# A change to a kernel

A Trainium2 kernel in raw Bass. Each change is traced through the code before it is run; then its result is given, and at the end why.

## The inputs

The reference program's inputs, by name, type and shape:

~~~text
x: float32 [625, 512]
src: int32 [20625]
dst: int32 [20625]
L0_gnn_t0: float32 [1]
L0_gnn_mw1_0: float32 [512, 1024]
L0_gnn_mb1_0: float32 [1024]
L0_gnn_mlg_0: float32 [1024]
L0_gnn_mlb_0: float32 [1024]
L0_gnn_mw2_0: float32 [1024, 512]
L0_gnn_mb2_0: float32 [512]
L0_gnn_t1: float32 [1]
L0_gnn_mw1_1: float32 [512, 1024]
L0_gnn_mb1_1: float32 [1024]
L0_gnn_mlg_1: float32 [1024]
L0_gnn_mlb_1: float32 [1024]
L0_gnn_mw2_1: float32 [1024, 512]
L0_gnn_mb2_1: float32 [512]
L0_gnn_t2: float32 [1]
L0_gnn_mw1_2: float32 [512, 1024]
L0_gnn_mb1_2: float32 [1024]
L0_gnn_mlg_2: float32 [1024]
L0_gnn_mlb_2: float32 [1024]
L0_gnn_mw2_2: float32 [1024, 512]
L0_gnn_mb2_2: float32 [512]
L0_gnn_lng_1: float32 [512]
L0_gnn_lnb_1: float32 [512]
L0_gnn_lng_2: float32 [512]
L0_gnn_lnb_2: float32 [512]
L0_gnn_cw: float32 [1536, 512]
L0_gnn_cb: float32 [512]
L0_mix_Wq: float32 [512, 512]
L0_mix_bq: float32 [512]
L0_mix_Wk: float32 [512, 512]
L0_mix_bk: float32 [512]
L0_mix_Wv: float32 [512, 512]
L0_mix_bv: float32 [512]
L0_mix_Wp: float32 [512, 512]
L0_mix_bp: float32 [512]
L0_mix_gamma_q: float32 [1]
L0_mix_beta_q: float32 [1]
L0_mix_gamma_k: float32 [1]
L0_mix_beta_k: float32 [1]
L0_mix_qG1: float32 [64, 64]
L0_mix_qG2: float32 [64, 64]
L0_mix_kG1: float32 [64, 64]
L0_mix_kG2: float32 [64, 64]
L0_ffn_router_w: float32 [64, 512]
L0_ffn_bias: float32 [64]
L0_ffn_shared_w_gate: float32 [2, 256, 512]
L0_ffn_shared_w_up: float32 [2, 256, 512]
L0_ffn_shared_w_down: float32 [2, 512, 256]
L0_ffn_w_gate: float32 [64, 256, 512]
L0_ffn_w_up: float32 [64, 256, 512]
L0_ffn_w_down: float32 [64, 512, 256]
~~~

## The kernel

This version passes the check below. Parts that the changes do not touch are left out, as marked.

~~~python
from contextlib import ExitStack
import concourse.bass as bass
from concourse import mybir
F32 = mybir.dt.float32
F32R = mybir.dt.float32r
BF16 = mybir.dt.bfloat16
F16 = mybir.dt.float16
I32 = mybir.dt.int32
ACT = mybir.ActivationFunctionType
ALU = mybir.AluOpType
AX = mybir.AxisListType
RMAX = bass.bass_isa.ReduceOp.max
N = 625
T = 125
NT = N // T
D = 512
H = 1024
P = 128
KD = D // P
KH = H // P
TP = N + 1
HALVES = [(0, 314), (314, 312)]
NL = 3
EDGES = 20625
CH = EDGES // T
# ... lines 26 to 31 stand in the diff
CAP = int(N * TOPK * 2.0 / E)
WE = KD * 2 * F + (F // P) * D
WA = KD * 2 * F
FAR = 200.0
# ... lines 36 to 43 left out
AGG_BANK = [0, 2, 6, 0, 2]
# ... lines 45 to 50 left out
def gps_kernel(nc, x, src, dst, cols, rows, w1, w2, cw, wmix, gmix, router, rbias, shared, experts, out):
    xn2 = nc.dram_tensor("xn2_scratch", (N, D), F32, kind="Internal").ap()
    yrow = nc.dram_tensor("yrow_scratch", (N * WIDE, D), F32, kind="Internal").ap()
    with ExitStack() as ctx:
        base = [16512]
        def sb(name, shape, dt, at=None):
            size = {F32: 4, F32R: 4, I32: 4, BF16: 2, F16: 2}[dt]
            for s in shape[1:]:
                size *= s
            if at is None:
                at = base[0]
                base[0] += -(-size // 32) * 32
                assert base[0] <= 229344, (name, base[0])
            return nc.alloc_sbuf_tensor_at(name, shape, dt, offset=at)
        def cut(o, n):
            return slice(o, o + n)
        sems = {}
        def S(name):
            if name not in sems:
                sems[name] = ctx.enter_context(nc.semaphore(name))
            return sems[name]
        RG_WORDS = 5008 + 8192 + 4096 + 10240 + 6250
        rg_at = base[0]
        RG = sb("split_operands", [P, RG_WORDS], F32R)
        o_xt, o_w1, o_cw, o_e, o_at = 0, 5008, 13200, 17296, 27536
        def rg(o, *dims, p=P):
            n = 1
            for q in dims:
                n *= q
            v = RG[0:p, o:o + n]
            if len(dims) == 2:
                v = v.rearrange("p (a b) -> p a b", a=dims[0])
            if len(dims) == 3:
                v = v.rearrange("p (a b c) -> p a b c", a=dims[0], b=dims[1])
            return v
        def pair(o, *dims, p=P):
# ... lines 87 to 89 left out
            return rg(o, *dims, p=p), rg(o + n, *dims, p=p)
# ... lines 91 to 95 left out
        W1 = pair(o_w1, KD, H)
        CW = pair(o_cw, KD, D)
        W2 = pair(o_e, KH, D)
        EX = pair(o_e, NT, D, p=T)
# ... lines 100 to 105 stand in the diff
        QT = KT
        PK = pair(o_w1, NT, D, p=T)
        PQ = pair(o_e, KD, TP)
        OT = pair(o_w1, KD, TP)
        KV = pair(o_w1 + 5120, KD, 256)
        GM = pair(o_w1 + 7168, 4, P)
        XF = pair(o_at, KD, N)
        RW = sb("router_weights", [P, KD, E], F32, at=rg_at + 4 * (o_at + 5000))
        SG = [pair(o_w1 + 6144 * s, KD, 2 * F) for s in range(2)]
        SD = [pair(o_w1 + 6144 * s + 4096, 2, D) for s in range(2)]
        ST = pair(o_at + 5256, 2 * T)
        ring_at = [17296, 17296 + WE, 17296 + 2 * WE, 5008, 5008 + WE, 17296 + 3 * WE]
        RING = [sb(f"expert_weights{r}", [P, WE], F32, at=rg_at + 4 * o) for r, o in enumerate(ring_at)]
        GU_lo = [sb(f"gate_up_lo{r}", [P, WA], F32R, at=rg_at + 4 * o) for r, o in enumerate(ring_at)]
        GU_hi = [rg(o_xt + WA * i, WA) for i in range(2)]
        XO = sb("x_out", [T, NT, D], F32)
        XC = sb("x_cur", [T, NT, D], F32)
        fg_at = base[0]
        FG = sb("work", [P, 13312], F32)
        def fg(o, *dims, p=P):
            n = 1
            for q in dims:
                n *= q
            v = FG[0:p, o:o + n]
            if len(dims) == 2:
                v = v.rearrange("p (a b) -> p a b", a=dims[0])
            if len(dims) == 3:
                v = v.rearrange("p (a b c) -> p a b c", a=dims[0], b=dims[1])
            return v
        HN = fg(0, NT, D, p=T)
        STG = [fg(2560 + 2048 * i, 2048) for i in range(2)]
        BC1_all = fg(6656, H)
        BC2_all, BCG_all, BCB_all = [fg(7680 + 512 * i, D) for i in range(3)]
        BC1, BC2, BCG, BCB = [v[0:T] for v in (BC1_all, BC2_all, BCG_all, BCB_all)]
        YY = [fg(9216 + 1024 * i, H, p=T) for i in range(2)]
        RR = fg(11264, 8 * T)
        EE = [fg(11264 + 512 * i, D, p=T) for i in range(2)]
        EE_first = [fg(9728 + 1024 * i, D, p=T) for i in range(2)]
        EP = [fg(12288 + 512 * i, D, p=T) for i in range(2)]
        LN = fg(12288, D, p=T)
        LN2 = fg(12800, D, p=T)
        DEN = [LN, LN2]
        MT = [fg(9216 + 1024 * i, 512) for i in range(2)]
        MT2 = [fg(9728 + 1024 * i, 512) for i in range(2)]
        MT3 = [fg(11264 + 512 * i, 512) for i in range(2)]
        PREP = sb("adjacency_prep", [P, 2154], F32, at=rg_at + 4 * (o_at + 4096))
        iota_i = PREP[0:T, 0:N + 1].bitcast(I32)
        gidx_i = PREP[0:1, cut(626, 2 * CH)].rearrange("p (a b) -> p a b", a=2).bitcast(I32)
# ... lines 154 to 156 left out
        los, his = [fg(2560 + 700 * i, NT - 1, CH, p=1) for i in range(2)]
        gsteps = fg(3960, NT, NG, p=1)
        srcf, dst_neg = [fg(4130 + 2 * CH * i, 2 * CH, p=T) for i in range(2)]
        iota_h = FG[0:T, 4790:4790 + 313].bitcast(F16)
        steps = FG[0:T, 5104:5104 + 313].bitcast(F16)
        one_hot_src = FG[0:T, 6656:6656 + G * 313].bitcast(BF16).rearrange("p (g n) -> p g n", g=G)
        step_dst = FG[0:T, 8224:8224 + G * 63].bitcast(BF16).rearrange("p (g n) -> p g n", g=G)
        srci = fg(8544, CH, p=T).bitcast(I32)
        dsti = fg(8712, CH, p=T).bitcast(I32)
        adj = FG[0:T, cut(9216, 2 * N)].rearrange("p (i s n) -> p i s n", i=2, s=NT)
        cum = [fg(o, NT, T + 1, p=T) for o in (5418, 10466)]
        zero_b = FG[0:T, 8880:9136].bitcast(BF16)
        MRP, KEY = [fg(320 * i, NT, E, p=T) for i in range(2)]
        ones_e = fg(640, E, p=T)
        SHO = [fg(1024 + 512 * i, D, p=T) for i in range(2)]
        KEYT = fg(5632, N, p=E)
        TBL = fg(6272, 120, p=E)
        LOG, MSK, KRK = [fg(9240 + 320 * i, NT, E, p=T) for i in range(3)]
        GATK = fg(12320, NT, TOPK, p=T)
        PICK = fg(4096, NT, E, p=T)
# ... lines 177 to 182 stand in the diff
        OS = [fg(0 + 512 * i, D, p=CAP) for i in range(4)]
        YL = [rg(o, NT, D, p=T).bitcast(F32) for o in (11152, 11152 + NT * D, 29584)] + [XC] + [
            rg(ring_at[r], NT, D, p=T).bitcast(F32) for r in (4, 5)]
        ident = sb("ident", [P, P], F32)
        colp = sb("colp", [P, NW], F32)
        gb = sb("gb", [P, 8], F32)
        mhalf = sb("mhalf", [T, NT], F32)
        tiny = sb("tiny", [T, 1], F32)
        zero_c = sb("zero_c", [T, 1], F32)
        one_c = sb("one_c", [T, 1], F32)
        stats = sb("stats", [T, NT, 2, 6], F32)
        mv = sb("mv", [T, NT, 2], F32)
        rstd = sb("rstd", [T, NT], F32)
        st_m = sb("st_m", [T, 2, 6], F32)
        mv_m = sb("mv_m", [T, 4], F32)
        st_o = sb("st_o", [T, 1, 6], F32)
        mv_o = sb("mv_o", [T, 4], F32)
        zmx = sb("zmx", [T, NT + 3], F32)
        lohi = sb("lohi", [1, 3, NT], F32)
        lohi_i = sb("lohi_i", [1, 3, NT], I32)
        ones_b = sb("ones_b", [T, P], BF16)
        tok_i = sb("tok_i", [CAP, E], I32)
        row_i = sb("row_i", [CAP, E], I32)
        RBC_all = sb("router_bias", [P, E], F32)
        RBC = RBC_all[0:T]
        nid_i = sb("nid_i", [T, NT], I32)
        nid = sb("nid", [T, NT], F32)
        r8 = sb("r8", [T, NT, 8], F32)
        rsm = sb("rsm", [T, 4, NT], F32)
        rden = sb("rden", [T, 8], F32)
        ps = ctx.enter_context(nc.psum_tensor("ps", [P, 8, 512], F32))
        pe, dve, act, pool, sp = nc.tensor, nc.vector, nc.scalar, nc.gpsimd, nc.sync
        def f(ap):
            return ap.bitcast(F32)
        TOKENS = ((0, 112), (112, 13))
        def by_rows(dst, src, name, queues):
            for (p0, pn), q in zip(TOKENS, queues):
                q.dma_start(dst[p0:p0 + pn], src[p0:p0 + pn]).then_inc(S(name), 16)
        def mm3(o, a, b, start, stop):
# ... lines 222 to 227 stand in the diff
            return v[0:T, :].rearrange("p (c n) -> p c n", c=KD)
        def two_banks(b):
            return ps[0:T, b:b + 2, :].rearrange("p b (c a n) -> p (b c) a n", c=2, a=2)
        def phi_k_banks(t):
# ... lines 232 to 245 left out
        A_ = slice(None)
# ... lines 247 to 257 left out
        def g1(ins):
            gstep[0] += 1
            ins.then_inc(S("pool_step"), 1)
            pool.wait_ge(S("pool_step"), gstep[0])
# ... lines 262 to 268 left out
        for n, m, w in (("wv", 2, WMA), ("wk", 1, WMB)):
            for k in range(2):
                piece(f"{n}{k}", wmv[m][:, 2 * k:2 * k + 2, :], sub(w, A_, cut(2 * k, 2), A_))
# ... lines 272 to 274 left out
        for L in range(NL):
            gone = ("mix_out_ps", NT) if L == 0 else ("w1_ps", 2 * NT * L)
            for k in range(2):
                piece(f"w1_{L}{k}", w1v[L][:, 2 * k:2 * k + 2, :], sub(W1, A_, cut(2 * k, 2), A_), gone)
# ... lines 279 to 293 left out
        def split_hi(name):
# ... lines 295 to 299 left out
            act.activation(plan[i][2][0], staged(i), ACT.Copy).then_inc(S("weight_hi"), 1)
        def split_lo(name, q):
# ... lines 302 to 305 left out
            q.tensor_tensor(plan[i][2][1], staged(i), f(plan[i][2][0]), ALU.subtract).then_inc(S("weight_lo"), 1)
# ... lines 307 to 336 left out
        def _(eng):
# ... lines 338 to 362 left out
                load(n)
            sp.dma_start(RBC_all[:], rbias.partition_broadcast(P)).then_inc(S("rbias_in"), 16)
            sp.wait_ge(S("vector_consts"), 1)
            for q in range(NT):
                sp.dma_start(yrow.rearrange("(q p k) (h n) -> q p (k h) n", p=T, k=WIDE, h=2)[q][:, 0:2 * TOPK, :],
                             zero_b.bitcast(F32).unsqueeze(1).to_broadcast([T, 2 * TOPK, D // 2])).then_inc(S("scratch_clear"), 16)
            sp.wait_ge(S("adj_diff"), NT)
            r = 3 * D
            for L in range(NL):
                for n in (f"w1_{L}0", f"w1_{L}1"):
                    load(n)
                if L:
                    sp.wait_ge(S("x_next"), NT * L)
                sp.dma_start(BC1_all, rows[r:r + H].partition_broadcast(P)).then_inc(S("rows_in"), 16)
# ... lines 377 to 386 left out
            sp.wait_ge(S("agg_ps"), NT * NL)
# ... lines 388 to 438 left out
        def _(eng):
            g1(pool.memset(ident[:], 0.0))
            pool.affine_select(out=ident[:], in_=ident[:], compare_op=ALU.not_equal, fill=1.0, base=0,
                               pattern=[[-1, P]], channel_multiplier=1).then_inc(S("pool_consts"), 1)
            g1(pool.memset(mhalf[:], -0.5))
            pool.iota(iota_i, pattern=[[1, N + 1]], base=0, channel_multiplier=0).then_inc(S("iota"), 1)
            pool.iota(gidx_i, pattern=[[int(FAR) + 1, 2], [1, CH]], base=-int(FAR), channel_multiplier=0).then_inc(S("iota"), 1)
            pool.iota(nid_i[:], pattern=[[T, NT]], base=0, channel_multiplier=1).then_inc(S("iota"), 1)
            pool.memset(f(XT[0][:, :, N:TP]), 0.0)
            pool.memset(f(XT[1][:, :, N:TP]), 0.0)
# ... lines 449 to 468 left out
            pool.wait_ge(S("in_norm"), NT)
            pool.wait_ge(S("pk_lo"), PKU + 8)
            g1(pool.tensor_tensor(BC2, BC2, BC1[:, D:H], ALU.add))
            for t in range(NT):
# ... lines 473 to 478 stand in the diff
                def mlp_rstd(i):
                    n = NT * L + i
                    rsqrt(mv_m[:, 2:3], mv_m[:, 1:2], 1, "mlp_var", n + 1, "mlp_rstd")
                    pool.wait_ge(S("mlp_rstd"), n + 1)
                    g1(pool.tensor_tensor(mv_m[:, 3:4], mv_m[:, 0:1], mv_m[:, 2:3], ALU.mult))
                    pool.tensor_tensor(mv_m[:, 3:4], zero_c[:], mv_m[:, 3:4], ALU.subtract).then_inc(S("mlp_nmr"), 1)
# ... lines 485 to 487 left out
                def add_x(d):
                    pool.wait_ge(S("quot"), NT * L + d + 1)
                    pool.tensor_tensor(HN[:, d, :], HN[:, d, :], XC[:, d, :], ALU.add).then_inc(S("h"), 1)
# ... lines 491 to 529 left out
            def shared_add(n):
                t = n % NT
                pool.wait_ge(S("shared_sb"), n + 1)
                pool.tensor_tensor(XO[:, t, :], XO[:, t, :], SHO[n % 2], ALU.add).then_inc(S("shared_add"), 1)
# ... lines 534 to 568 left out
        def _(eng):
# ... lines 570 to 572 left out
            def tr_hi(t):
                act.wait_ge(S("xt_tr"), t + 1)
                act.activation(XT[0][:, :, cut(t * T, T)], ps[:, t % 2, 0:KD * T].rearrange("p (k n) -> p k n", k=KD),
                               ACT.Copy).then_inc(S("xt_hi"), 1)
            def v_hi(t):
                act.wait_ge(S("v_sb"), t + 1)
                act.activation(values(VV[0], t), by_pair(MT[t % 2]), ACT.Copy).then_inc(S("v_hi"), 1)
# ... lines 580 to 596 left out
            def proj_sb(u):
                q = u >= 8
                h, c = divmod(u % 8, KD)
                n0, nn = HALVES[h]
# ... lines 601 to 606 left out
            def proj_hi(u):
                h, c = divmod(u % 8, KD)
                n0, nn = HALVES[h]
# ... lines 610 to 612 left out
                act.activation(KT[0][:, c, cut(n0, nn)], MT2[u % 2][:, 0:nn], ACT.Copy).then_inc(S("kt_hi"), 1)
# ... lines 614 to 616 left out
            def pk_scale(t):
# ... lines 618 to 620 left out
                act.activation(by_pair(MT[t % 2]), phi_k_banks(t)[:, :, 0, :], ACT.Copy, scale=0.125).then_inc(S("pk_a"), 1)
            def pk_square(t):
                act.wait_ge(S("pk_ab"), t + 1)
                a1(act.activation(MT3[t % 2][0:T, :], MT3[t % 2][0:T, :], ACT.Square))
                act.activation(PK[0][:, t, :], MT3[t % 2][0:T, :], ACT.Copy).then_inc(S("pk_hi"), 1)
            def pq_scale(u):
                nn = HALVES[u // KD][1]
# ... lines 628 to 630 left out
                act.activation(MT[u % 2][:, 0:nn], ps[:, 2 + u % 2, 0:nn], ACT.Copy, scale=0.125).then_inc(S("pk_a"), 1)
            def pq_square(u):
                h, c = divmod(u, KD)
                n0, nn = HALVES[h]
                act.wait_ge(S("pk_ab"), PKU + u + 1)
                a1(act.activation(MT3[u % 2][:, 0:nn], MT3[u % 2][:, 0:nn], ACT.Square))
                act.activation(PQ[0][:, c, cut(n0, nn)], MT3[u % 2][:, 0:nn], ACT.Copy).then_inc(S("pk_hi"), 1)
# ... lines 638 to 664 left out
            for h in range(2):
                last = act.activation(kv_block(KV[0], h), kv_part(h), ACT.Copy)
# ... lines 667 to 680 left out
            def attn_hi(t):
                act.wait_ge(S("xt_tr"), NT + t + 1)
                act.activation(OT[0][:, :, cut(t * T, T)], ps[:, t % 2, 0:KD * T].rearrange("p (k n) -> p k n", k=KD),
                               ACT.Copy).then_inc(S("xt_hi"), 1)
            def exponential(L, s):
                n = NT * L + s
                if s >= 2:
                    act.wait_ge(S("e_lo"), n - 1)
                act.activation(exp_at(L, s), HN[:, s, :], ACT.Exp, scale=colp[0:T, cut(COL_S + 4 + L, 1)],
                               bias=zmx[:, NT + 2:NT + 3]).then_inc(S("exp"), 1)
            def weighted_hi(L, s):
                act.wait_ge(S("em"), NT * L + s + 1)
                act.activation(EM[0][:, s, :], EP[s % 2], ACT.Copy).then_inc(S("em_hi"), 1)
            def exponential_hi(L, s):
                act.wait_ge(S("exp"), NT * L + s + 1)
                act.activation(EX[0][:, s, :], exp_at(L, s), ACT.Copy).then_inc(S("e_hi"), 1)
            def adj_copy(j):
# ... lines 698 to 703 stand in the diff
            def adj_to_hi(j):
                act.wait_ge(S("adj_diff"), j + 1)
                act.activation(AT_hi[:, :, cut(j * T, T)], adj[:, j % 2, :, :], ACT.Copy).then_inc(S("adj_hi"), 1)
            for t in range(3):
# ... lines 708 to 740 left out
            for L in range(NL):
                if L:
                    act.wait_ge(S("zmax_neg"), L + 1)
                for s in range(0 if L else 2, NT + 1):
                    if s < NT:
                        exponential(L, s)
                    if s >= 1 and (L or s > 2):
# ... lines 748 to 753 stand in the diff
                    n = NT * L + d
                    act.wait_ge(S("agg_ps"), n + 1)
                    if d >= 2:
                        act.wait_ge(S("quot"), n - 1)
                    act.activation(DEN[d % 2], ps[0:T, AGG_BANK[d], :], ACT.Identity, bias=tiny[:]).then_inc(S("den"), 1)
                def h_hi(i):
                    act.wait_ge(S("h_tr"), NT * L + i + 1)
                    act.activation(HT[i % 2][0], ps[:, 4, 0:4 * T], ACT.Copy).then_inc(S("ht_hi"), 1)
# ... lines 762 to 774 left out
                def r_hi(i):
# ... lines 776 to 780 left out
                    for h in range(2):
                        act.wait_ge(S("relu"), 2 * n + h + 1)
                        act.activation(RT[i % 2][0][:, cut(500 * h, 500)], RR[:, cut(500 * h, 500)], ACT.Copy).then_inc(S("r_hi"), 1)
                def xi_hi(i):
                    act.wait_ge(S("x_tr"), NT * L + i + 1)
                    act.activation(XI[i][0], ps[:, 6, 0:4 * T], ACT.Copy).then_inc(S("xi_hi"), 1)
# ... lines 787 to 812 left out
            def fin_hi(t):
                act.wait_ge(S("xt_tr"), 2 * NT + t + 1)
                act.activation(XF[0][:, :, cut(t * T, T)], ps[:, FT_BANK[t], 0:KD * T].rearrange("p (k n) -> p k n", k=KD),
                               ACT.Copy).then_inc(S("xt_hi"), 1)
# ... lines 817 to 829 left out
            def shared_hi(n):
                act.wait_ge(S("ht_ps"), n + 1)
                act.activation(ST[0], ps[:, 6, 0:2 * T], ACT.Copy).then_inc(S("s_t_hi"), 1)
            def shared_out(n):
# ... lines 834 to 836 left out
                act.activation(SHO[n % 2], ps[0:T, SD_BANK[n % 2], :], ACT.Copy, scale=0.5).then_inc(S("shared_sb"), 1)
            def gate_up_hi(e):
# ... lines 839 to 841 left out
                act.activation(GU_hi[e % 2], RING[e % RINGS][:, 0:WA], ACT.Copy).then_inc(S("weight_hi"), 1)
            def xe_hi(e):
                act.wait_ge(S("xe_ps"), e + 1)
                act.wait_ge(S("gu_ps"), NSH + e - 1)
                act.activation(XE[e % 2][0], ps[:, e % 2, 0:KD * CAP], ACT.Copy).then_inc(S("xe_hi"), 1)
# ... lines 847 to 850 left out
            def scale(e):
# ... lines 852 to 856 left out
                act.activation(OS[e % 4], ps[0:CAP, 6 + e % 2, 0:D], ACT.Copy).then_inc(S("scaled"), 1)
# ... lines 858 to 864 left out
            for v, b, n in ((KEYT[:, 0:4 * T], 1, 4), (KEYT[:, 4 * T:N], 0, 1)):
                act.wait_ge(S("key_ps"), NT)
                act.activation(v, ps[0:E, b, 0:n * T], ACT.Copy, scale=-1.0).then_inc(S("key_sb"), 1)
# ... lines 868 to 892 left out
        def _(eng):
            def row_var(t):
                v1(dve.bn_stats(stats[:, t, 0, :], XO[:, t, :]))
                v1(dve.bn_aggr(mv[:, t, :], stats[:, t, 0, :]))
                dve.tensor_scalar(mv[:, t, 1:2], mv[:, t, 1:2], 1e-5, None, ALU.add).then_inc(S("in_var"), 1)
            def row_norm(t):
                dve.wait_ge(S("in_rstd"), max(t, 1))
                dve.tensor_scalar(XC[:, t, :], XO[:, t, :], mv[:, t, 0:1], rstd[:, cut(t, 1)],
                                  ALU.subtract, ALU.mult).then_inc(S("in_norm"), 1)
            def tr_lo(t):
                dve.wait_ge(S("xt_hi"), t + 1)
                dve.tensor_tensor(XT[1][:, :, cut(t * T, T)], ps[:, t % 2, 0:KD * T].rearrange("p (k n) -> p k n", k=KD),
                                  f(XT[0][:, :, cut(t * T, T)]), ALU.subtract).then_inc(S("xt_lo"), 1)
            def v_sum(t):
# ... lines 907 to 909 left out
                dve.tensor_tensor(MT[t % 2][0:T, :], ps[0:T, 2 + t % 2, :], BC1[:, 0:D], ALU.add).then_inc(S("v_sb"), 1)
            def v_low(t):
                dve.wait_ge(S("v_hi"), t + 1)
                dve.tensor_tensor(values(VV[1], t), by_pair(MT[t % 2]), f(values(VV[0], t)), ALU.subtract).then_inc(S("v_lo"), 1)
# ... lines 914 to 922 left out
            dve.sem_inc(S("one_hot_free"), G)
# ... lines 924 to 927 left out
            dve.wait_ge(S("iota"), 3)
# ... lines 929 to 936 left out
            dve.tensor_scalar(mv[:, 0:2, 1], mv[:, 0:2, 1], 1e-5, None, ALU.add).then_inc(S("in_var"), 1)
# ... lines 938 to 958 left out
            dve.tensor_scalar(gb[:, 4:8], colp[:, COL_BK:COL_BK + 4], colp[:, COL_S + 2:COL_S + 3], colp[:, COL_S + 3:COL_S + 4],
                              ALU.mult, ALU.add).then_inc(S("gb"), 1)
# ... lines 961 to 970 left out
            def proj_lo(u):
                h, c = divmod(u % 8, KD)
                n0, nn = HALVES[h]
                dve.wait_ge(S("kt_hi"), u + 1)
                dve.tensor_tensor(KT[1][:, c, cut(n0, nn)], MT2[u % 2][:, 0:nn], f(KT[0][:, c, cut(n0, nn)]),
                                  ALU.subtract).then_inc(S("kt_lo"), 1)
# ... lines 977 to 981 left out
            def pk_low(t):
                dve.wait_ge(S("pk_hi"), t + 1)
                dve.tensor_tensor(PK[1][:, t, :], MT3[t % 2][0:T, :], f(PK[0][:, t, :]), ALU.subtract).then_inc(S("pk_lo"), 1)
            def pq_mul(u):
                nn = HALVES[u // KD][1]
                dve.wait_ge(S("pk_a"), PKU + u + 1)
                dve.wait_ge(S("pk_lo"), PKU + u - 1)
                dve.tensor_tensor(MT3[u % 2][:, 0:nn], ps[:, u % 2, 0:nn], MT[u % 2][:, 0:nn], ALU.mult).then_inc(S("pk_ab"), 1)
            def pq_low(u):
                h, c = divmod(u, KD)
                n0, nn = HALVES[h]
                dve.wait_ge(S("pk_hi"), PKU + u + 1)
                dve.tensor_tensor(PQ[1][:, c, cut(n0, nn)], MT3[u % 2][:, 0:nn], f(PQ[0][:, c, cut(n0, nn)]),
                                  ALU.subtract).then_inc(S("pk_lo"), 1)
# ... lines 996 to 1057 left out
            def zmax_neg(L):
                dve.wait_ge(S("zmax_all"), L + 1)
                dve.tensor_scalar(zmx[:, NT + 2:NT + 3], zmx[:, NT + 1:NT + 2], -1.0, LIFT, ALU.mult, ALU.add).then_inc(S("zmax_neg"), 1)
# ... lines 1061 to 1080 left out
            def weighted_lo(L, s):
                dve.wait_ge(S("em_hi"), NT * L + s + 1)
                dve.tensor_tensor(EM[1][:, s, :], EP[s % 2], f(EM[0][:, s, :]), ALU.subtract).then_inc(S("em_lo"), 1)
            def exponential_lo(L, s):
                dve.wait_ge(S("e_hi"), NT * L + s + 1)
                dve.tensor_tensor(EX[1][:, s, :], exp_at(L, s), f(EX[0][:, s, :]), ALU.subtract).then_inc(S("e_lo"), 1)
            def mix_add(t):
                dve.wait_ge(S("mix_out_ps"), t + 1)
                dve.wait_ge(S("x_rows"), t + 1)
                dve.tensor_tensor(XO[:, t, :], XO[:, t, :], ps[0:T, 2 + t % 2, :], ALU.add).then_inc(S("mix_out_add"), 1)
            for t in range(NT + 1):
                if t < NT:
# ... lines 1093 to 1103 left out
                    dve.sem_inc(S("attn"), 1)
                if t == 0:
                    pq_low(7)
                if t >= 1:
                    dve.wait_ge(S("xt_hi"), NT + t)
                    dve.tensor_tensor(OT[1][:, :, cut((t - 1) * T, T)], ps[:, (t - 1) % 2, 0:KD * T].rearrange("p (k n) -> p k n", k=KD),
                                      f(OT[0][:, :, cut((t - 1) * T, T)]), ALU.subtract).then_inc(S("xt_lo"), 1)
# ... lines 1111 to 1118 left out
            def adj_difference(j):
                dve.wait_ge(S("adj_sb"), j + 1)
                if j >= 2:
                    dve.wait_ge(S("adj_lo"), j - 1)
                dve.tensor_tensor(adj[:, j % 2, :, :], cum[j % 2][:, :, 1:T + 1], cum[j % 2][:, :, 0:T],
                                  ALU.subtract).then_inc(S("adj_diff"), 1)
            def adj_low(j):
                dve.wait_ge(S("adj_hi"), j + 1)
                dve.tensor_tensor(AT_lo[:, :, cut(j * T, T)], adj[:, j % 2, :, :], f(AT_hi[:, :, cut(j * T, T)]),
                                  ALU.subtract).then_inc(S("adj_lo"), 1)
            def source_one_hots(group, lo):
                for i in range(G):
                    dve.wait_ge(S("one_hot_free"), group * G + i + 1)
                    dve.tensor_scalar(one_hot_src[:, i, :], iota_h, srcf[:, bass.ds(lo + i, 1)], None,
                                      ALU.is_equal).then_inc(S("one_hot"), 1)
# ... lines 1134 to 1149 left out
                    adj_difference(j - 1)
                if j >= 2:
                    adj_low(j - 2)
            adj_difference(NT - 1)
# ... lines 1154 to 1159 stand in the diff
            for L in range(NL):
                if L:
# ... lines 1162 to 1167 stand in the diff
                        weighted_lo(L, s - 1)
                    if s < NT:
                        exponential_lo(L, s)
# ... lines 1171 to 1177 stand in the diff
                    dve.wait_ge(S("den"), n + 1)
                    v1(dve.reciprocal(DEN[d % 2], DEN[d % 2]))
                    dve.tensor_tensor(HN[:, d, :], ps[0:T, AGG_BANK[d] + 1, :], DEN[d % 2], ALU.mult).then_inc(S("quot"), 1)
                def h_lo(i):
                    dve.wait_ge(S("ht_hi"), NT * L + i + 1)
                    dve.tensor_tensor(HT[i % 2][1], ps[:, 4, 0:4 * T], f(HT[i % 2][0]), ALU.subtract).then_inc(S("ht_lo"), 1)
                def y_half(i, h):
# ... lines 1185 to 1189 left out
                    dve.tensor_tensor(YY[i % 2][:, cut(D * h, D)], ps[0:T, h, :], BC1[:, cut(D * h, D)], ALU.add).then_inc(S("y_sb"), 1)
                    dve.wait_ge(S("y_sb"), 2 * n + h + 1)
                    last = dve.bn_stats(st_m[:, h, :], YY[i % 2][:, cut(D * h, D)])
                    if h:
# ... lines 1194 to 1197 left out
                        dve.tensor_scalar(mv_m[:, 1:2], mv_m[:, 1:2], 1e-5, None, ALU.add).then_inc(S("mlp_var"), 1)
                def x_stats(t):
                    n = NT * L + t
                    dve.wait_ge(S("w2_ps"), n + 1)
                    dve.tensor_tensor(LN if L else XC[:, t, :], ps[0:T, W2_BANK[t], :], BC2, ALU.add).then_inc(S("w2_sb"), 1)
                    dve.wait_ge(S("w2_sb"), n + 1)
                    if L:
                        v1(dve.bn_stats(st_o[:, 0, :], LN))
                        v1(dve.bn_aggr(mv_o[:, 0:2], st_o[:, 0, :]))
                        dve.tensor_scalar(mv_o[:, 1:2], mv_o[:, 1:2], 1e-5, None, ALU.add).then_inc(S("out_var"), 1)
                def x_new(t):
                    if L:
                        dve.wait_ge(S("out_rstd"), NT * (L - 1) + t + 1)
                        v1(dve.scalar_tensor_tensor(out=LN, in0=LN, scalar=mv_o[:, 0:1], in1=BCG, op0=ALU.subtract, op1=ALU.mult))
                        v1(dve.scalar_tensor_tensor(out=LN2, in0=LN, scalar=mv_o[:, 2:3], in1=BCB, op0=ALU.mult, op1=ALU.add))
                        v1(dve.scalar_tensor_tensor(out=XC[:, t, :], in0=LN2, scalar=0.0, in1=XC[:, t, :], op0=ALU.max, op1=ALU.add))
                    dve.sem_inc(S("x_next"), 1)
                    if L + 1 < NL:
                        message(L + 1, t)
                def r_lo(i, h):
                    dve.wait_ge(S("r_hi"), 2 * (NT * L + i) + h + 1)
                    dve.tensor_tensor(RT[i % 2][1][:, cut(500 * h, 500)], RR[:, cut(500 * h, 500)], f(RT[i % 2][0][:, cut(500 * h, 500)]),
                                      ALU.subtract).then_inc(S("r_lo"), 1)
                def fin_stats(t):
                    dve.wait_ge(S("cw_add"), NT * (NL - 1) + t + 1)
                    v1(dve.bn_stats(stats[:, t, 0, :], XO[:, t, :]))
                    v1(dve.bn_aggr(mv[:, t, :], stats[:, t, 0, :]))
                    dve.tensor_scalar(mv[:, t, 1:2], mv[:, t, 1:2], 1e-5, None, ALU.add).then_inc(S("fin_var"), 1)
                def fin_norm(t):
                    dve.wait_ge(S("fin_rstd"), t + 1)
                    dve.tensor_scalar(XC[:, t, :], XO[:, t, :], mv[:, t, 0:1], rstd[:, cut(t, 1)],
                                      ALU.subtract, ALU.mult).then_inc(S("fin_norm"), 1)
# ... lines 1230 to 1276 left out
            def fin_lo(t):
                dve.wait_ge(S("xt_hi"), 2 * NT + t + 1)
                dve.tensor_tensor(XF[1][:, :, cut(t * T, T)], ps[:, FT_BANK[t], 0:KD * T].rearrange("p (k n) -> p k n", k=KD),
                                  f(XF[0][:, :, cut(t * T, T)]), ALU.subtract).then_inc(S("xt_lo"), 1)
            def choose(t):
# ... lines 1282 to 1289 left out
                dve.scalar_tensor_tensor(out=KEY[:, t, :], in0=KRK[:, t, :], scalar=nid[:, cut(t, 1)], in1=MSK[:, t, :],
                                         op0=ALU.add, op1=ALU.mult).then_inc(S("key"), 1)
            def shared_lo(n):
                dve.wait_ge(S("s_t_hi"), n + 1)
                dve.tensor_tensor(ST[1], ps[:, 6, 0:2 * T], f(ST[0]), ALU.subtract).then_inc(S("s_t_lo"), 1)
# ... lines 1295 to 1343 left out
            for n in range(1, NSH - 1):
                for part in range(2):
                    if part:
                        shared_lo(n)
                    if taken < 15:
                        take_eight(taken)
                        taken += 1
                        if taken == 15:
                            dve.sem_inc(S("table_sb"), 1)
# ... lines 1353 to 1355 left out
            dve.tensor_scalar(row_i[:], ps[0:CAP, 5, 0:E], -float(WIDE * WIDE), FIRST * WIDE, ALU.mult, ALU.add).then_inc(S("tables"), 1)
            def gate_up_lo(e):
                dve.wait_ge(S("weight_hi"), len(plan) + e + 1)
                dve.tensor_tensor(GU_lo[e % RINGS][:], RING[e % RINGS][:, 0:WA], f(GU_hi[e % 2]), ALU.subtract).then_inc(S("weight_lo"), 1)
            def xe_lo(e):
                dve.wait_ge(S("xe_hi"), e + 1)
                dve.tensor_tensor(XE[e % 2][1], ps[:, e % 2, 0:KD * CAP], f(XE[e % 2][0]), ALU.subtract).then_inc(S("xe_lo"), 1)
# ... lines 1363 to 1416 left out
        def _(eng):
# ... lines 1418 to 1435 left out
            def proj(u):
                w = WMA if u >= 8 else WMB
                h, c = divmod(u % 8, KD)
                n0, nn = HALVES[h]
# ... lines 1440 to 1465 left out
            def phi_q(u):
                h, c = divmod(u, KD)
                n0, nn = HALVES[h]
# ... lines 1469 to 1474 left out
                mm3(ps[:, u % 2, 0:nn], sub(GM, A_, 1, A_), sub(QT, A_, c, cut(n0, nn)), True, True).then_inc(S("pk_ps"), 1)
# ... lines 1476 to 1559 left out
            for j in range(NT):
                groups, before = counts[j], befores[j]
                if j >= 2:
                    pe.wait_ge(S("adj_sb"), j - 1)
                elif j:
                    pe.wait_ge(S("mix_out_add"), NT)
                count(before, first=True)
                with pe.Fori(1, groups) as q:
                    count(before + q)
                count(before + groups, last_of_tile=True)
# ... lines 1570 to 1580 stand in the diff
                    if n >= 1:
                        pe.wait_ge(S("ht_lo"), n)
                    for k in range(KD):
                        last = pe.transpose(ps[:, 4, cut(k * T, T)], HN[:, i, cut(k * P, P)], ident[0:T, 0:T])
                    last.then_inc(S("h_tr"), 1)
                def times_w1(i):
# ... lines 1587 to 1590 left out
                    for b in range(2):
                        if i:
                            pe.wait_ge(S("y_sb"), 2 * (n - 1) + b + 1)
                        for k in range(KD):
                            last = mm3(ps[0:T, b, :], sub(HT[i % 2], A_, cut(k * T, T)), sub(W1, A_, k, cut(b * D, D)), k == 0, k == KD - 1)
# ... lines 1596 to 1606 left out
                def times_w2(i):
                    n = NT * L + i
                    if n >= 1:
                        pe.wait_ge(S("w2_sb"), n)
                    for k in range(KH):
                        if k % 4 == 0:
                            pe.wait_ge(S("r_lo"), 2 * n + k // 4 + 1)
                        last = mm3(ps[0:T, W2_BANK[i], :], sub(RT[i % 2], A_, cut(k * T, T)), sub(W2, A_, k, A_), k == 0, k == KH - 1)
# ... lines 1615 to 1623 left out
                def times_cw(i):
                    n = NT * L + i
                    pe.wait_ge(S("xi_lo"), n + 1)
                    if n >= 1:
                        pe.wait_ge(S("cw_add"), n if CW_BANK[i] == 7 and i < 4 else n - 1)
                    for k in range(KD):
                        last = mm3(ps[0:T, CW_BANK[i], :], sub(XI[i], A_, cut(k * T, T)), sub(CW, A_, k, A_), k == 0, k == KD - 1)
# ... lines 1631 to 1633 left out
                first = [(0, 0), (0, 1), (1, 0), (1, 1), (2, 0), (2, 1), (3, 0), (4, 0), (3, 1), (4, 1)]
                if not L:
                    first = [(0, 1), (0, 0), (1, 1), (1, 0), (2, 1), (2, 0), (3, 0), (4, 0), (3, 1), (4, 1)]
                for s, d in first:
# ... lines 1638 to 1656 stand in the diff
                times_w1(1)
                h_tr(3)
                y_transpose(0)
                times_w1(2)
# ... lines 1661 to 1696 left out
            def route(t):
                pe.wait_ge(S("xt_lo"), 2 * NT + t + 1)
                if t == 0:
                    pe.wait_ge(S("rw_in"), 48)
                    pe.wait_ge(S("w2_sb"), NT * NL - 1)
                elif t == 1:
                    pe.wait_ge(S("w2_sb"), NT * NL)
# ... lines 1704 to 1726 left out
            def shared_down(n):
# ... lines 1728 to 1733 left out
                else:
                    pe.wait_ge(S("cw_add"), NT * NL)
# ... lines 1736 to 1836 left out
    for L in range(1, NL):
# ... lines 1838 to 1857 left out
~~~

## The check

Each version is built for the chip and then run in the instruction-level simulator with its race detector on. The run must end, and the outputs must be finite and agree with the reference within bounds. A version can fail by a data race, a semaphore race, a deadlock, NaN or inf, wrong values, a read of memory that it has not written, or a refusal by the build. The simulator fills memory that was never written with NaN and refuses most reads of bytes that still belong to an earlier tile. The race detector takes semaphore waits and drains, with what follows from them, as order. Queue order serves between TensorE's matmuls and transposes, except in the row-tile case below; on another engine it does not order a compute instruction's write after an earlier compute instruction's read, whatever the distance. It also counts as data races, when nothing orders them, two engines on one PSUM bank and 32-partition quadrant, reads included; two matmuls from different row tiles of one tiling mode into one bank and quadrant; and two Pool instructions in which different Q7 cores both read or both write the same 16 partitions, the cores being counted from each operand's start partition. A wait on an engine's compute instruction covers its earlier compute instructions. Most reads of SBUF or PSUM bytes last written under another tensor's name are refused, padding included.

## Change 1, to the kernel above

~~~diff
--- before.py
+++ after.py
@@ -26,6 +26,11 @@
 G = 5
 NG = CH // G
 MIN_GROUPS = 2
+MANY = 2048
+SLOTS = EDGES // (MANY + 1)
+PICKED = NT * SLOTS
+MARK = 512
+REST_HALVES = [(0, 314), (313, 312)]
 E = 64
 F = 256
 TOPK = 6
@@ -100,6 +105,8 @@
         EM = pair(o_e + 5120, NT, D, p=T)
         AT_hi = rg(o_at, NT, N, p=T)
         AT_lo = rg(o_at + 3125, NT, N, p=T)
+        REST = rg(o_at + 3125, N, p=PICKED)
+        SEL_rest = rg(o_at + 3752, NT, PICKED, p=T)
         WMA, WMB = pair(o_cw, KD, D), pair(o_at, KD, D)
         VV = pair(o_e, NT, KD * 130, p=T)
         KT = pair(o_e + 5200, KD, TP)
@@ -177,6 +184,15 @@
         SIL = [fg(7720 + 256 * i, F, p=P) for i in range(2)]
         HG = [fg(8232 + 256 * i, F, p=P) for i in range(2)]
         HTF = [fg(8744 + 256 * i, 2 * CAP) for i in range(2)]
+        before_tile = FG[0:T, 8544:8544 + 63].bitcast(BF16)
+        SELP = sb("selected", [T, PICKED * NT], F32R, at=fg_at + 4 * 8608)
+        SEL_first = SELP[:].rearrange("p (s r) -> p s r", s=NT)
+        many = FG[0:T, 8860:8863].bitcast(BF16)
+        degree, degree_tile = [fg(8864 + 6 * i, NT, p=T) for i in range(2)]
+        slot = fg(11096, PICKED, p=T)
+        slot_i = fg(11160, PICKED, p=T).bitcast(I32)
+        ESP = sb("selected_rows", [PICKED, 2 * D], F32R, at=fg_at + 4 * 10240)
+        ES = ESP[:].rearrange("p (a n) -> p a n", a=2)
         XEP = sb("expert_x", [P, 4 * KD * CAP], F32R, at=fg_at + 4 * 5632)
         XE = [[XEP[:, cut(KD * CAP * (2 * i + part), KD * CAP)] for part in range(2)] for i in range(2)]
         XG = [fg((10216, 2048)[i // 4] + 512 * (i % 4), D, p=CAP) for i in range(AHEAD)]
@@ -222,6 +238,9 @@
             pe.matmul(o, a[1], b[0], start=start, stop=False)
             pe.matmul(o, a[0], b[1], start=False, stop=False)
             return pe.matmul(o, a[0], b[0], start=False, stop=stop)
+        def mm2(o, a, b, start, stop):
+            pe.matmul(o, a, b[1], start=start, stop=False)
+            return pe.matmul(o, a, b[0], start=False, stop=stop)
         def sub(p, *ix):
             return (p[0][ix], p[1][ix])
         def by_pair(v):
@@ -473,6 +492,22 @@
                 pool.tensor_tensor(XO[:, t, :], XO[:, t, :], BC2, ALU.add).then_inc(S("x_rows"), 1)
             def fin_rstd(t):
                 rsqrt(rstd[:, cut(t, 1)], mv[:, t, 1:2], 1, "fin_var", t + 1, "fin_rstd")
+            pool.wait_ge(S("ranges"), 1)
+            g1(pool.memset(before_tile, 1.0))
+            g1(pool.affine_select(out=before_tile, in_=before_tile, compare_op=ALU.is_gt, fill=0.0, base=0,
+                                  pattern=[[1, T + 1]], channel_multiplier=-1))
+            g1(pool.affine_select(out=before_tile, in_=before_tile, compare_op=ALU.not_equal, fill=float(MARK), base=0,
+                                  pattern=[[1, T + 1]], channel_multiplier=-1))
+            pool.wait_ge(S("e_lo"), 2)
+            g1(pool.iota(slot_i, pattern=[[1, PICKED]], base=MARK, channel_multiplier=0))
+            pool.tensor_copy(slot, slot_i)
+            for j in range(NT):
+                pool.wait_ge(S("adj_sb"), j + 1)
+                g1(pool.tensor_tensor(degree_tile if j else degree, cum[j % 2][:, :, T], cum[j % 2][:, :, 0], ALU.subtract))
+                pool.sem_inc(S("degree"), 1)
+                if j:
+                    g1(pool.tensor_tensor(degree, degree, degree_tile, ALU.add))
+            pool.tensor_scalar(many[:, 0:NT], degree, float(MANY), None, ALU.is_gt).then_inc(S("many"), 1)
             for L in range(NL):
                 if L:
                     zmax_all(L)
@@ -698,6 +733,7 @@
                 act.wait_ge(S("one_hot_free"), (befores[j] + counts[j] + 1) * G + G)
                 if j >= 2:
                     act.wait_ge(S("adj_diff"), j - 1)
+                    act.wait_ge(S("degree"), j - 1)
                 act.activation(cum[j % 2][:, 0:4, :], ps[0:T, 2 * (j % 2), 0:4 * (T + 1)].rearrange("p (s n) -> p s n", s=4),
                                ACT.Copy, scale=0.5)
                 act.activation(cum[j % 2][:, 4, :], ps[0:T, 2 * (j % 2) + 1, 0:T + 1], ACT.Copy, scale=0.5).then_inc(S("adj_sb"), 1)
@@ -748,6 +784,18 @@
                         weighted_hi(L, s - 1)
                     if s < NT:
                         exponential_hi(L, s)
+                act.wait_ge(S("picked_ps"), L + 1)
+                if not L:
+                    act.wait_ge(S("adj_lo"), NT)
+                for i in range(2):
+                    last = act.activation(ES[:, i, :], ps[0:PICKED, 4 + i, :], ACT.Copy)
+                last.then_inc(S("picked"), 1)
+                if not L:
+                    act.wait_ge(S("rest_ps"), 1)
+                    for h, (n0, nn) in enumerate(REST_HALVES):
+                        last = act.activation(REST[:, cut(n0, nn)], ps[0:PICKED, 6 + h, 0:nn], ACT.Copy)
+                    last.then_inc(S("rest"), 1)
+                    act.activation(SEL_rest, f(SEL_first), ACT.Copy).then_inc(S("rest"), 1)
                 for nme in (f"w1_{L}0", f"w1_{L}1"):
                     split_hi(nme)
                 def denominator(d):
@@ -1154,6 +1202,11 @@
             def cw_add(L, t):
                 dve.wait_ge(S("cw_ps"), NT * L + t + 1)
                 dve.tensor_tensor(XO[:, t, :], XO[:, t, :], ps[0:T, CW_BANK[t], :], ALU.add).then_inc(S("cw_add"), 1)
+            def select():
+                dve.wait_ge(S("rank_ps"), 1)
+                for s in range(NT):
+                    last = dve.tensor_scalar(SEL_first[:, s, :], slot, float(-SLOTS * s), ps[0:T, 5, s:s + 1], ALU.add, ALU.is_equal)
+                last.then_inc(S("select"), 1)
             def xi_lo(L, i):
                 dve.wait_ge(S("xi_hi"), NT * L + i + 1)
                 dve.tensor_tensor(XI[i][1], ps[:, 6, 0:4 * T], f(XI[i][0]), ALU.subtract).then_inc(S("xi_lo"), 1)
@@ -1162,6 +1215,11 @@
                     zmax_neg(L)
                     xi_lo(L - 1, NT - 1)
                 for s in range(0 if L else 2, NT + 1):
+                    if s == 3:
+                        if L:
+                            cw_add(L - 1, NT - 2)
+                        else:
+                            select()
                     if s < NT:
                         exp_times_message(L, s)
                     if s >= 1 and (L or s > 2):
@@ -1171,7 +1229,6 @@
                     if not L and s >= NT - 1:
                         adj_low(s - 1)
                 if L:
-                    cw_add(L - 1, NT - 2)
                     cw_add(L - 1, NT - 1)
                 def quotient(d):
                     n = NT * L + d
@@ -1570,11 +1627,37 @@
             for L in range(NL):
                 def aggregate(d, s):
                     b = AGG_BANK[d]
-                    a = (AT_hi[:, s, cut(d * T, T)], AT_lo[:, s, cut(d * T, T)])
-                    mm3(ps[0:T, b, :], a, sub(EX, A_, s, A_), s == 0, s == NT - 1)
-                    last = mm3(ps[0:T, b + 1, :], a, sub(EM, A_, s, A_), s == 0, s == NT - 1)
-                    if s == NT - 1:
-                        last.then_inc(S("agg_ps"), 1)
+                    a = AT_hi[:, s, cut(d * T, T)]
+                    mm2(ps[0:T, b, :], a, sub(EX, A_, s, A_), s == 0, False)
+                    mm2(ps[0:T, b + 1, :], a, sub(EM, A_, s, A_), s == 0, False)
+                def sources_before():
+                    pe.wait_ge(S("many"), 1)
+                    pe.matmul(ps[0:T, 5, 0:NT], before_tile[:, 0:T], many[:, 0:NT], start=True, stop=True).then_inc(S("rank_ps"), 1)
+                def pick():
+                    if L:
+                        pe.wait_ge(S("cw_add"), NT * L - 1)
+                        pe.wait_ge(S("w2_sb"), NT * L - 1)
+                        pe.wait_ge(S("rest"), 2)
+                    else:
+                        pe.wait_ge(S("select"), 1)
+                    for i, v in enumerate((EX, EM)):
+                        for s in range(NT):
+                            last = pe.matmul(ps[0:PICKED, 4 + i, :], (SEL_rest if L else SEL_first)[:, s, :], v[0][:, s, :],
+                                             start=s == 0, stop=s == NT - 1)
+                    last.then_inc(S("picked_ps"), 1)
+                def remainders():
+                    pe.wait_ge(S("adj_lo"), NT)
+                    for h, (n0, nn) in enumerate(REST_HALVES):
+                        for s in range(NT):
+                            last = pe.matmul(ps[0:PICKED, 6 + h, 0:nn], SEL_first[:, s, :], AT_lo[:, s, cut(n0, nn)],
+                                             start=s == 0, stop=s == NT - 1)
+                    last.then_inc(S("rest_ps"), 1)
+                def add_remainders(d):
+                    pe.wait_ge(S("picked"), L + 1)
+                    pe.wait_ge(S("rest"), 1)
+                    for i in range(2):
+                        last = pe.matmul(ps[0:T, AGG_BANK[d] + i, :], REST[:, cut(d * T, T)], ES[:, i, :], start=False, stop=True)
+                    last.then_inc(S("agg_ps"), 1)
                 def h_tr(i):
                     n = NT * L + i
                     pe.wait_ge(S("h"), n + 1)
@@ -1638,19 +1721,28 @@
                     pe.wait_ge(S("e_lo"), NT * L + s + 1)
                     pe.wait_ge(S("em_lo"), NT * L + s + 1)
                     if not L and not s:
-                        pe.wait_ge(S("adj_lo"), d + 1)
+                        pe.wait_ge(S("adj_hi"), d + 1)
                         pe.wait_ge(S("adj_sb"), NT if d == 0 else NT - 1)
                     aggregate(d, s)
+                    if not L and (s, d) == (1, 0):
+                        sources_before()
+                    if (s, d) == (4, 0):
+                        pick()
+                    if not L and (s, d) == (3, 1):
+                        remainders()
+                for d in range(2):
+                    add_remainders(d)
                 if L:
                     pe.wait_ge(S("cw_add"), NT * L)
                 for d in range(2, NT):
                     if not L:
-                        pe.wait_ge(S("adj_lo"), d + 1)
+                        pe.wait_ge(S("adj_hi"), d + 1)
                     if d >= 3:
                         h_tr(d - 3)
                         pe.wait_ge(S("quot"), NT * L + d - 2)
                     for s in range(NT):
                         aggregate(d, s)
+                    add_remainders(d)
                 weights(f"w1_{L}1")
                 times_w1(0)
                 h_tr(2)
~~~

### Trace

1. Hunks in order.
 - Constants: G=5, CH=165; MANY=2048, SLOTS=20625//2049=10, PICKED=50, MARK=512, REST_HALVES.
 - RG views: REST at o_at+3125 on 50 partitions, SEL_rest at o_at+3752.
 - FG views: before_tile, many, degree, degree_tile, slot, slot_i; tensors SELP and ESP laid over FG.
 - mm2: two products in place of three.
 - Pool: before_tile, slot, five degree rounds, semaphores "degree" and "many".
 - ACT: a "degree" wait in adj_copy; copies to ES, REST, SEL_rest; "picked", "rest".
 - DVE: select(), and cw_add(L-1, 3) moved to s==3.
 - PE: aggregate on AT_hi only; sources_before (bank 5), pick (4, 5), remainders (6, 7), add_remainders (aggregate banks); adj_lo waits become adj_hi.

2. RG addresses. AT_lo is words 30661..33785. REST is 30661..31285, SEL_rest 31288..31537. PREP starts at 27536+4096=31632, so it is clear of both. REST and SEL_rest overwrite AT_lo rows s=0 and s=1. Could AT_lo still be wanted? Its only reader now is remainders, whose last matmul raises "rest_ps"; ACT runs `act.wait_ge(S("rest_ps"), 1)` first. DVE's writes end at adj_lo 5, which both PE and ACT await. AT_lo, REST and SEL_rest all carry RG's name. Closed.

3. FG addresses. before_tile 8544..8606, SELP 8608..8857, many 8860..8862, degree 8864..8868, degree_tile 8870..8874; zero_b starts at 8880 and step_dst ends at 8538. These lie on srci (8544..8708) and dsti (8712..8876), old input casts. Pool first does `pool.wait_ge(S("ranges"), 1)`; the increment of "ranges" is left out, so whether it follows both reads cannot be seen. SELP also lies on BCG (8192..8703) and BCB (8704..9215). Their loads are in left-out lines; x_new uses them only for L≥1, and the printed row loads for L≥1 follow `x_next`. That is after "den", which covers ACT's earlier SEL_rest copy. Nothing printed shows a clash.

4. slot 11096..11145 begins exactly where cum[1] ends (10466+630). slot_i is 11160..11209. Both lie in EE_first[1] (10752..11263). Pool waits e_lo 2; DVE's exponential_lo(1) and its earlier instructions are covered, so readers for s=0,1 are done. slot is read in select after many, rank_ps: many is a later Pool instruction than the copy. Closed.

5. ESP 10240..11263 covers half of adj[1], cum[1], slot and YY[1]. At L=0 ACT waits picked_ps 1 and adj_lo 5. The chain many → rank_ps → select → picked_ps covers Pool's cum reads and DVE's slot read; adj_lo 5 covers DVE's adj and cum reads. For L≥1, the last YY[1] use is a PE transpose for i=3, ahead of pick on PE, and picked_ps covers it. YY[1] is next written after w1_ps, later on PE than all add_remainders. Both ES halves are written under "selected_rows" before each read. Closed.

6. Pool trips. j=0: wait adj_sb 1, degree = cum[0] end minus start, g1, degree=1. j=1: degree_tile from cum[1], degree=2, then the sum under g1. j=4: adj_sb 5, degree=5, sum, then many. ACT at j=2 waits degree 1, which is the read of cum[0]; at j=4 it waits 3. Correct slots. Every dependent Pool pair has g1 between; all operands start at partition 0. No PSUM operand is on Pool.

7. Arithmetic of the selection. affine_select forms x−p: 1 where x>p, 512 where x==p, 0 otherwise. The product gives, for a source with degree >2048, 512 plus its rank within the tile; for others at most 10. At most 10 sources can have 2049 edges out of 20625, so rank ≤9. select tests 512+r−10s == 512+rank, so r=10s+rank: distinct in 0..49. Unselected sources give ≤10, below the least test value 472. 512+9 is an fp32 PSUM sum of exact bf16 products. Correct.

8. Does dropping a_lo lose accuracy? An entry with lo ≠ 0 must exceed what the hi form holds exactly. If counts to 2048 are exact there, which the Trainium skill does not say, only picked sources have remainders. REST holds those against ES = EX hi and EM hi; the product of the two low parts is left out, as it was in `mm3`. Closed on that condition.

9. PE at L=0: (0,1) waits adj_hi 2, adj_sb 4, then banks 2,3; (0,0) waits adj_sb 5, banks 0,1. After (1,0), sources_before. DVE reaches s==3 having done e_lo 3; PE needs only e_lo 2, em_lo 2 there, so rank_ps arrives. After (4,0), pick waits select, so bank 5's DVE reads are over. After (3,1), remainders write banks 6,7. add_remainders waits picked and rest 1 before d=2 opens banks 6,7. h_tr(0) takes bank 4 after that. No cycle: ACT's waits for picked_ps come after its s loop and all adj_to_hi, which precede.

10. L=1: pick waits cw_add 4, w2_sb 4, rest 2. cw_add(0,3) sits at DVE s==3 and needs cw_ps 4, which PE issued before the layer's aggregate list. If it had stayed after the loop it would still be reachable; as moved, no cycle. CW_BANK and W2_BANK are left out, so whether tile 4 uses bank 5 cannot be seen; w2_sb 5 follows anyway from message(1,4) feeding e_lo. agg_ps rises once per d in the order 0..4, as den expects.

11. add_remainders: K=50 from partition 0, output `start=False, stop=True` into groups opened at s==0. Row position 0, as the K=125 matmuls; no second row tile. The Trainium skill lets a flagless matmul add where the bit is set, and aggregate set it over 125 partitions.

12. select's operands: slot in SBUF, one immediate, one pointer in PSUM, one tensor input; legal for VectorE. Five outputs are disjoint and fill all 250 words of SELP.

13. REST copies: h=0 writes columns 0..313, h=1 writes 313..624, both on ACT with no wait between. Column 313 is written twice. Is that a race? The values are equal (same SEL, same AT_lo column). The check denies queue order expressly to a write after an earlier read; here it is write after write on one strict-FIFO queue. Step 4's style of closing by semaphore is not available, so this stays open as a possible B. PE's overlap is only a double read of AT_lo.

14. Weighing. No certain fault appears on the printed lines. The ranked risks are the double write of column 313 (data race), then the unseen BCG/BCB loads and "ranges". The riskiest new access is ES over YY[1] and cum[1], closed by `act.wait_ge(S("picked_ps"), L + 1)`. The forecast is a pass, with column 313 the main doubt.

Verdict before the run: it passes the check (chance of passing: 62 in 100).

### Result

The version failed with a data race.

~~~text
RaceCondition: Single-core race (core 0)
WRITE(work_65) without proper synchronization with prior op READ(work_65) which is Pool instruction #53, but this WRITE is only synchronized with Pool instructions through #49. The current op is SDMA packets on HWDGE queue of SP (qSPDynamicHW) engines 0,1,2,3,4,5,6,7,8,9,10,11,12,13,14,15 (#22 on engine 0).
Prior Instruction I-574 :  PL TensorTensor wait:S[adj_sb]>=5 out=[dt.float32@work_65_set+8870:[[13312, 125], [1, 5]]] in=[dt.float32@work_65_set+5543:[[13312, 125], [126, 5]], dt.float32@work_65_set+5418:[[13312, 125], [126, 5]]] op=AluOpType.subtract  update:S[pool_step]++1
Current Instruction I-130 :  SP DMACopy wait:S[weight_lo]>=6 out=[dt.float32@work_65_set+4608:[[13312, 128], [1024, 2], [1, 1024]]] in=[dt.float32@w1_in_set:[[1024, 128], [131072, 2], [1, 1024]]] queue=qSPDynamicHW mode=Copy oob_is_err=True cce_op=AluOpType.bypass single_packet=False ant_dge_precooked=True  update:S[stage_in1]+=16
~~~

## Trying a fix

The current instruction loads a W1 piece by `load(n)` into work words 4608..6655, which is STG[1]. The prior one reads words 5418 and 5543 with step 126: the first and last columns of cum[0], the Pool's `degree_tile` subtraction at j=4, after adj_sb 5. SP waits `adj_diff` NT before these loads; that covers DVE's reads of cum. It reaches back to Pool only through adj_copy(4), whose `degree` wait of 3 covers the j=2 subtraction. Counting Pool's compute instructions back from #53 puts that at #49, as printed. The change's new read of cum in the degree loop set this off. SP must wait for all five subtractions. One wait on `degree` before the layer loop covers both W1 loads; the printed ES and YY[1] writes over cum[1] are ordered through `many`.

~~~diff
--- before.py
+++ after.py
@@ -387,4 +387,5 @@
                              zero_b.bitcast(F32).unsqueeze(1).to_broadcast([T, 2 * TOPK, D // 2])).then_inc(S("scratch_clear"), 16)
             sp.wait_ge(S("adj_diff"), NT)
+            sp.wait_ge(S("degree"), NT)
             r = 3 * D
             for L in range(NL):
~~~

Degree 5 is raised after the j=4 subtraction has completed under `g1`, so the load can no longer overtake it. The wait should not deadlock: adj_diff 5 already implies adj_sb 5, and adj_copy(4) needed degree 3, so Pool is past its e_lo wait and needs nothing from later loads. What remains is a fault hidden behind this one: the doubly written column 313 or row loads in left-out lines. A pass is likely. Chance of passing: 85 in 100.

The patched version failed with a data race.

~~~text
RaceCondition: Single-core race (core 0)
WRITE(split_operands_49) without proper synchronization with prior op WRITE(split_operands_49) which is Activation instruction #305, but this WRITE is only synchronized with Activation instructions through #302.
Prior Instruction I-2071 : ACT Activation wait:S[rest_ps]>=1 out=[dt.float32r@split_operands_49_set+30661:[[33786, 50], [1, 314]]] in=[dt.float32@ps_set+3072:[[4096, 50], [1, 314]], 0, 1, 0] func=ActivationFunctionType.Copy 
Current Instruction I-2072 : ACT Activation out=[dt.float32r@split_operands_49_set+30974:[[33786, 50], [1, 312]]] in=[dt.float32@ps_set+3584:[[4096, 50], [1, 312]], 0, 1, 0] func=ActivationFunctionType.Copy  update:S[rest]++1
~~~

### A second try, on top of the first

The first fault is gone, and another that it hid now shows: the `degree` wait let the run reach the REST copies. This is the double write that step 13 left open. Prior instruction, Activation #305, writes 314 words from 30661, so up to 30974. The current one writes 312 words from 30974, column 313 of REST, and is ordered after Activation only through #302. `REST_HALVES` with starts 0 and 313 set it off. Equal values and one queue give no order here. Either the two copies must be ordered or column 313 written once. Skipping it in the second copy, in source and destination, needs no wait and leaves PE's product widths alone. ES halves and SEL_rest, at 31288, are disjoint from it.

~~~diff
--- before.py
+++ after.py
@@ -795,5 +795,5 @@
                     act.wait_ge(S("rest_ps"), 1)
                     for h, (n0, nn) in enumerate(REST_HALVES):
-                        last = act.activation(REST[:, cut(n0, nn)], ps[0:PICKED, 6 + h, 0:nn], ACT.Copy)
+                        last = act.activation(REST[:, cut(n0 + h, nn - h)], ps[0:PICKED, 6 + h, h:nn], ACT.Copy)
                     last.then_inc(S("rest"), 1)
                     act.activation(SEL_rest, f(SEL_first), ACT.Copy).then_inc(S("rest"), 1)
~~~

With h=0 the copy still fills columns 0..313; with h=1 it fills 314..624 from bank words 1..311, 311 words. Together that is all 625 columns once, so the writes no longer meet and each column keeps its value. The second copy still raises `rest`, whose wait covers the first. An odd count is already written to AT_hi. A later fault, in the L≥1 reuse of banks 4 and 5 or in left-out loads, remains possible, but a pass is likely. Chance of passing: 85 in 100.

The patched version passed the check.

The pass confirms that the two patched races are gone and that no other fails this check; it was not run on a chip. Both are cured: the reads are awaited, and column 313 is written once. The double write's values were equal, so that hunk takes away a redundant write: `REST` holds the same values with it, and what it mends is the race that the check counts. The first hunk keeps the W1 loads from overlapping Pool's last subtractions, and for the load into `STG[1]` that overlap was the fault. The second hunk was not run alone.

## Why change 1 failed

The check takes semaphore waits and drains, with what follows from them, as order: a DMA's write needs such a path from every earlier read of its bytes by an engine. In the starting kernel, SP's `adj_diff` wait gave it, since DVE's `adj_difference` was the only printed reader of `cum`.

The second run gives the other rule: two writes of the same bytes by ScalarE count as a race unless waits or drains order them, equal values and one queue notwithstanding. The starting kernel has neither copy.

For the first fault a chip is exposed too: the Trainium skill's architecture overview says engines synchronize only through semaphores and calls unsynced access a real hazard. Weights landing first would give wrong degrees; how often was not measured.

The trace in hindsight. Step 6 stopped short. It checked only ACT as the next writer of `cum` ("ACT at j=2 waits degree 1") and concluded "Correct slots." Step 3 compared the new views' addresses but never placed `STG[1]` against `cum[0]`, although Pool's read of `cum` was new. The printed definitions `fg(2560 + 2048 * i, 2048)` and `for o in (5418, 10466)`, with SP's `adj_diff` wait just before the w1 `load(n)`, were enough to raise the question. The body of `load` is left out, so that the load fills `STG[1]` is shown only by the words in the message.

Step 5 also miscounts: 10240..10465 is 226 of the 625 words of `adj[1]`, about a third, not half; its conclusion stands.

Step 13's doubt about column 313 was a different pair from the one first reported, but a sound one: the second run reported it. Leaving it open as a possible failure and still forecasting a pass was the slip. Step 14 ranked it first and did not list the pair that failed first. Its "No certain fault appears on the printed lines" was wrong: both `REST` copies are printed, and the check lets queue order serve between TensorE's matmuls and transposes, not between two ScalarE compute writes of the same word.

To carry over. When a change adds a reader to a reused buffer, list every later writer of those bytes, staging DMAs under other views included, and check that each writer's wait reaches the new reader's last read of those bytes before that write. Where two writes by an engine other than TensorE share even one word, order them by a wait or a drain, or write it once.
